# A change to a kernel

A Trainium2 kernel in raw Bass. Each change is traced through the code before it is run; then its result is given, and at the end why.

## The inputs

From the reference program:

~~~python
kernel_name = 'mk_prb_d1_jaxref_r8_3da866'
~~~

The reference program's inputs, by name, type and shape:

~~~text
L0_attn_x: float32 [16, 256, 128]
L0_attn_in_proj_w: float32 [4, 384, 128]
L0_attn_in_proj_b: float32 [4, 384]
L0_attn_out_proj_w: float32 [4, 128, 128]
L0_attn_out_proj_b: float32 [4, 128]
L0_attn_ffn1_w: float32 [4, 512, 128]
L0_attn_ffn1_b: float32 [4, 512]
L0_attn_ffn2_w: float32 [4, 128, 512]
L0_attn_ffn2_b: float32 [4, 128]
L0_attn_ln1_w: float32 [4, 128]
L0_attn_ln1_b: float32 [4, 128]
L0_attn_ln2_w: float32 [4, 128]
L0_attn_ln2_b: float32 [4, 128]
L0_attn_final_w: float32 [128]
L0_attn_final_b: float32 [128]
L0_ffn_router_prob: float32 [4, 256, 4]
L0_ffn_norm_w: float32 [128]
L0_ffn_norm_b: float32 [128]
L0_ffn_q_w: float32 [128, 128]
L0_ffn_q_b: float32 [128]
L0_ffn_k_w: float32 [128, 128]
L0_ffn_k_b: float32 [128]
L0_ffn_v_w: float32 [128, 128]
L0_ffn_v_b: float32 [128]
L0_ffn_o_w: float32 [128, 128]
L0_ffn_o_b: float32 [128]
~~~

## The kernel

This version passes the check below. Parts that the changes do not touch are left out, as marked.

~~~python
from contextlib import ExitStack
import numpy as np
import concourse.bass as bass
from concourse import mybir
F32 = mybir.dt.float32
F32R = mybir.dt.float32r
BF16 = mybir.dt.bfloat16
ALU = mybir.AluOpType
ACT = mybir.ActivationFunctionType
AX = mybir.AxisListType
P = 128
BATCH, T, D = 16, 256, 128
NT = T // P
LAYERS, FF = 4, 512
NF = FF // P
EPS = 1e-5
GROUPS = 4
CH = D // GROUPS
COPIES = 3
PARTS = ((0, 0, 1), (0, 1, 0))
ALIBI_ROW = 96
MAX_ROW = 127
MASKED = -1e30
QUARTER = BATCH // 4
OT_BANK = 2
A_Q, A_K, A_V, A_BV, A_BQ, A_BK, A_LNW, A_LNB, A_COLS = 0, 128, 256, 384, 512, 513, 514, 515, 516
C_O, C_BO, C_W1, C_W2, C_B2, C_LNW, C_LNB, C_B1, C_COLS = 0, 128, 256, 768, 1280, 1408, 1409, 1410, 1414
CF_COLS = 256
class Plan:
    def __init__(self, name, heads, causal, feed_forward, rounds):
        self.name, self.heads, self.causal, self.feed_forward, self.rounds = name, heads, causal, feed_forward, rounds
        self.dh = D // heads
        self.hg = heads // GROUPS
        self.scale = float(np.float32((self.dh if causal else D) ** -0.5))
        self.max_chunks = NT * self.hg // 2
        self.exp_chunks = 3 if causal else 2
        self.slot = 16 if causal else 32
        self.stack_dmas = self.hg + 1
        self.units = 2 * rounds
    def slot_steps(self, s, last_layer):
        def at(names, unit):
            return [(name, unit) for name in names.split()]
# ... lines 43 to 50 left out
        after = [
            at("v v+", s + 1) + at("xt", s + 2),
            at("xt+", s + 2) + at("op", s - 1),
            at("op+", s - 1) + at("qk", s + 2),
            [("pv", s, 0)] + at("qk+", s + 2),
            at("end", s - 2) if last_layer else [],
            at("xn2", s - 1) if ff else [],
# ... lines 58 to 60 left out
            at("negt negt+", s + 1) + [("pv", s, 2)]]
        for k in range(2, 3 * GROUPS):
            g, ch = divmod(k, 3)
            if ch < self.exp_chunks:
# ... lines 65 to 68 left out
        out += at("f1 f1+", s - 1) if ff else []
        out += [("pv", s, GROUPS - 1)] + at("pv+", s) + at("stack+", s + 2)
        return out + (at("store", s - 2) if last_layer else [])
    def steps(self, n, last_layer=False):
        for step, off, *g in self.slot_steps(0, last_layer) + self.slot_steps(1, last_layer):
            u = 2 * n + off
            if not isinstance(n, int) or 0 <= u < self.units:
                yield step, u, off % 2, n + off // 2, g, off
EXPERT = Plan("F", 8, False, False, BATCH // 2)
FIRST_END = (LAYERS - 1) * BATCH // 2 + 1
ENCODER = Plan("L", 16, True, True, LAYERS * BATCH // 2)
class Semaphores:
    def __init__(self, sem, name):
        self.a_stats = sem(f"{name}_a_stats")
        self.a_mv = sem(f"{name}_a_mv")
        self.a_eps = sem(f"{name}_a_eps")
        self.a_rstd = sem(f"{name}_a_rstd")
        self.a_xn = sem(f"{name}_a_xn")
        self.a_xt = sem(f"{name}_a_xt")
        self.a_xnt = sem(f"{name}_a_xnt")
        self.a_mask = sem(f"{name}_a_mask")
        self.a_qk = sem(f"{name}_a_qk")
        self.a_v = sem(f"{name}_a_v")
        self.a_y = sem(f"{name}_a_y")
        self.a_hi = sem(f"{name}_a_hi")
        self.a_lo = sem(f"{name}_a_lo")
        self.a_vst = sem(f"{name}_a_vst")
        self.b_max = sem(f"{name}_b_max")
        self.b_red = sem(f"{name}_b_red")
        self.b_nt = sem(f"{name}_b_nt")
        self.b_negt = sem(f"{name}_b_negt")
        self.b_s = sem(f"{name}_b_s")
        self.b_exp = sem(f"{name}_b_exp")
        self.b_pv = sem(f"{name}_b_pv")
        self.c_ost = sem(f"{name}_c_ost")
        self.c_ot = sem(f"{name}_c_ot")
        self.c_rec = sem(f"{name}_c_rec")
        self.c_attn = sem(f"{name}_c_attn")
        self.c_at = sem(f"{name}_c_at")
# ... lines 108 to 123 left out
        self.c_done = sem(f"{name}_c_done")
        self.wa = sem(f"{name}_wa")
        self.wc = sem(f"{name}_wc")
        self.wa_ok = sem(f"{name}_wa_ok")
        self.wc_ok = sem(f"{name}_wc_ok")
        self.parts = [sem(f"{name}_parts{s}") for s in range(2)]
        self.lo_parts = [sem(f"{name}_lo_parts{s}") for s in range(2)]
        self.stk = [sem(f"{name}_stk{s}") for s in range(2)]
        self.nmax = [sem(f"{name}_nmax{s}") for s in range(2)]
def wait_past(eng, sem, value):
    if isinstance(value, int) and value <= 0:
        return
    eng.wait_ge(sem, value)
def settle(eng, passed):
    eng.sem_inc(passed, 1)
def rounds_of(eng, plan, body):
    body(-1)
    body(0)
    body(1)
    with eng.Fori(2, plan.rounds - 1) as n:
        body(n)
    body(plan.rounds - 1)
    body(plan.rounds)
def encoder_rounds(eng, body):
    body(-1)
    body(0)
    body(1)
    with eng.Fori(2, FIRST_END) as n:
        body(n)
    with eng.Fori(FIRST_END, ENCODER.rounds - 1) as n:
        body(n, last_layer=True)
    body(ENCODER.rounds - 1, last_layer=True)
    body(ENCODER.rounds, last_layer=True)
def build(nc, x_in, wa_l, wc_l, wa_f, wc_f, fin_w, rows_q, rows_k, rows_kf, seg_in, seg_out, out):
    with ExitStack() as ctx:
        def sb(name, shape, dt=F32):
            return ctx.enter_context(nc.sbuf_tensor(name, shape, dt))
        def ps(name, shape):
            return ctx.enter_context(nc.psum_tensor(name, shape, F32))
        def sem(name):
            return ctx.enter_context(nc.semaphore(name))
        state = sb("state", [P, BATCH, NT, D])
        rest = sb("rest", [P, BATCH, NT, D])
        wa = {"F": sb("wa_f", [P, A_COLS]), "L": sb("wa_l", [P, A_COLS])}
        wc = {"F": sb("wc_f", [P, CF_COLS]), "L": sb("wc_l", [P, C_COLS])}
        fin = sb("fin", [P, 2, D])
        seg_rows = sb("seg_rows", [P, T])
        seg_cols = sb("seg_cols", [P, NT, D])
        qbd = {"L": sb("qbd_l", [P, 2, ENCODER.heads, T], F32R), "F": sb("qbd_f", [P, 2, EXPERT.heads, T], F32R)}
        kst = {"L": sb("kst_l", [P, 2, GROUPS, T], F32R), "F": sb("kst_f", [P, 2, GROUPS, T], F32R)}
        probs = sb("probs", [P, GROUPS, 3, 512])
        vst = {"L": sb("vst_l", [P, 2, NT, 2, 8, 32]), "F": sb("vst_f", [P, 2, NT, 1, 8, 32])}
        stats = sb("stats", [P, 3, 2, NT, 6])
        mv = sb("mv", [P, 3, 2, NT, 2])
        veps = sb("veps", [P, 3, 2, NT])
        rstd = sb("rstd", [P, 3, 2, NT])
        stats_all = sb("stats_all", [P, BATCH * NT, 6])
        mv_all = sb("mv_all", [P, BATCH * NT, 2])
        veps_all = sb("veps_all", [P, BATCH * NT])
        rstd_all = sb("rstd_all", [P, BATCH * NT])
        half = sb("half", [P, BATCH * NT])
        xn = sb("xn", [P, 2, 2, NT, D])
        xnt = sb("xnt", [P, 2, 2, T])
        y = sb("y", [P, 2, 2 * T])
        hi = sb("hi", [P, 2, 2 * T], F32R)
        lo = sb("lo", [P, 2, 2 * T], F32R)
        negm = sb("negm", [P, 2, NT, 16])
        negt = sb("negt", [16, 2, NT, P], F32R)
        ost = sb("ost", [P, 2, 2, T])
        rec = sb("rec", [P, 2, 32])
        attn = sb("attn", [P, 2, NT, D])
        attnt = sb("attnt", [P, 2, T])
        xb = sb("xb", [P, 2, NT, D])
        xb2 = sb("xb2", [P, 2, NT, D])
        tmp = sb("tmp", [P, 2, NT, D])
        hid = sb("hid", [P, 2, NF, T])
        fo = sb("fo", [P, 2, NT, D])
        ident = sb("ident", [P, P])
        identb = sb("identb", [P, P], BF16)
# ... lines 203 to 206 left out
        split = {p.name: nc.dram_tensor(f"split_{p.name}", [2, 2, p.hg, COPIES, p.dh, GROUPS * T], F32,
                                        kind="Internal").ap() for p in (EXPERT, ENCODER)}
        dense = [ps("dense0", [P, 512]), ps("dense1", [P, 512])]
        mxp = ps("mxp", [P, 3, 512])
        exp_ps = ps("exp_ps", [P, 2, 512])
# ... lines 212 to 232 left out
        s_store = [sem(f"s_store{s}") for s in range(2)]
        passed_dve, passed_pool, passed_sp = sem("passed_dve"), sem("passed_pool"), sem("passed_sp")
        S = {p.name: Semaphores(sem, p.name) for p in (EXPERT, ENCODER)}
        in_rows = probs[ALIBI_ROW:P, :, :, :].rearrange("p a b c -> p (a b c)")
        k_row, q_row = GROUPS * T, ENCODER.heads * T
        constant = [in_rows[:, 0:k_row], in_rows[:, k_row:2 * k_row], in_rows[:, 2 * k_row:2 * k_row + q_row]]
        block = ctx.enter_context(nc.Block())
        @block.sync
        def _(sp):
            xv = x_in.rearrange("b (t p) d -> p b t d", p=P)
            for k in range(4):
                sp.dma_start(rest[:, 4 * k:4 * k + 4, :, :], xv[:, 4 * k:4 * k + 4, :, :]).then_inc(s_x[k], 16)
            for dst, src in ((wa["F"], wa_f), (wc["F"], wc_f), (fin, fin_w), (seg_rows, seg_in), (seg_cols, seg_out)):
                sp.dma_start(dst[:], src).then_inc(s_w, 16)
            for dst, src in zip(constant, (rows_kf, rows_k, rows_q)):
                sp.dma_start(dst, src).then_inc(s_rows, 16)
            def keep_parts(plan, q, u, r, s):
                wait_past(sp, q.stk[s], 16 * plan.stack_dmas * r)
                settle(sp, passed_sp)
                sp.wait_ge(q.a_hi, u + 1)
                for qk in range(2):
                    for copy in range(COPIES):
                        if PARTS[qk][copy] == 0:
                            dst = split[plan.name][s, qk, :, copy].rearrange("i d (g t) -> i (d g) t", t=T)
                            sp.dma_start(dst, hi[:, s, qk * T:(qk + 1) * T].bitcast(F32)).then_inc(q.parts[s], 16)
            def stack_queries_and_keys(plan, q, u, r, s):
                sc = split[plan.name][s]
                sp.wait_ge(q.parts[s], 16 * 4 * (r + 1))
                settle(sp, passed_sp)
                sp.wait_ge(q.lo_parts[s], 16 * 2 * (r + 1))
                settle(sp, passed_sp)
                wait_past(sp, q.b_s, plan.exp_chunks * GROUPS * (u - 1))
                settle(sp, passed_sp)
                rows = COPIES * plan.dh
                sp.dma_start(kst[plan.name][0:plan.hg * rows, s, :, :].bitcast(F32),
                             sc[1].rearrange("i c d (g t) -> (i c d) g t", t=T)).then_inc(q.stk[s], 16)
                qd = qbd[plan.name][:, s].bitcast(F32).rearrange("p (g i) t -> p g i t", g=GROUPS)
                for i in range(plan.hg):
                    sp.dma_start(qd[i * rows:(i + 1) * rows, :, i, :],
                                 sc[0, i].rearrange("c d (g t) -> (c d) g t", t=T)).then_inc(q.stk[s], 16)
            def share(plan, q, step, u, s, r):
                if step == "qk+":
                    keep_parts(plan, q, u, r, s)
                elif step == "stack+":
                    stack_queries_and_keys(plan, q, u, r, s)
                elif step == "negt+":
                    sp.wait_ge(q.b_negt, u + 1)
                    sp.dma_start(qbd[plan.name][MAX_ROW:MAX_ROW + 1, s, :, :].bitcast(F32),
                                 negt[0:plan.heads, s, :, :].bitcast(F32)).then_inc(q.nmax[s], 16)
            def expert_round(n):
                for step, u, s, r, *_ in EXPERT.steps(n):
                    share(EXPERT, S["F"], step, u, s, r)
            rounds_of(sp, EXPERT, expert_round)
            q, per = S["L"], BATCH // 2
            sp.dma_start(wa["L"][:], wa_l[0]).then_inc(q.wa, 16)
            sp.wait_ge(S["F"].c_done, BATCH)
            sp.wait_ge(q.wa, 16)
            def load_a(layer):
                sp.wait_ge(q.a_vst, BATCH * layer)
                settle(sp, passed_sp)
                sp.dma_start(wa["L"][:], wa_l[layer]).then_inc(q.wa, 16)
                sp.wait_ge(q.wa, 16 * (layer + 1))
                settle(sp, passed_sp)
            def load_c(layer):
                sp.wait_ge(q.c_done, BATCH * (layer + 1))
                settle(sp, passed_sp)
                sp.dma_start(wc["L"][:], wc_l[layer]).then_inc(q.wc, 16)
                sp.wait_ge(q.wc, 16 * (layer + 1))
                settle(sp, passed_sp)
# ... lines 302 to 318 left out
            def layer_rounds(layer, last=False):
                with sp.Fori(1, per - 1) as j:
                    encoder_round(per * layer + j, last_layer=last)
                encoder_round(per * layer + per - 1, last_of=None if last else layer, last_layer=last)
# ... lines 323 to 337 left out
        def _(pool):
# ... lines 339 to 353 left out
            def inverse_deviation_of_quarter(k, count):
                rows_ = slice(k * QUARTER * NT, (k + 1) * QUARTER * NT)
                pool.wait_ge(s_mv, count)
                pool.tensor_scalar(veps_all[:, rows_], mv_all[:, rows_, 1], EPS, None, ALU.add).then_inc(s_eps, 1)
                pool.wait_ge(s_eps, count)
                pool.tensor_tensor(rstd_all[:, rows_], veps_all[:, rows_], half[:, rows_], ALU.pow).then_inc(s_rstd, 1)
            def inverse_deviation(q, stage, u, s):
                k = "AC".index(stage)
                ready, eps, done = (q.a_mv, q.a_eps, q.a_rstd) if stage == "A" else (q.c_mv, q.c_eps, q.c_rstd)
                pool.wait_ge(ready, u + 1)
                settle(pool, passed_pool)
                pool.tensor_scalar(veps[:, k, s, :], mv[:, k, s, :, 1], EPS, None, ALU.add).then_inc(eps, 1)
                pool.wait_ge(eps, u + 1)
                pool.tensor_tensor(rstd[:, k, s, :], veps[:, k, s, :], half[:, 0:NT], ALU.pow).then_inc(done, 1)
            def steps(plan, n, last_layer=False):
                q = S[plan.name]
                for step, u, s, r, g, _ in plan.steps(n, last_layer):
                    if step == "ln":
                        inverse_deviation(q, "A", u, s)
                    elif step == "end":
                        b = u - (LAYERS - 1) * BATCH
                        pool.wait_ge(s_end_mv, b + 1)
                        settle(pool, passed_pool)
                        pool.tensor_scalar(veps[:, 2, s, :], mv[:, 2, s, :, 1], EPS, None, ALU.add).then_inc(s_end_eps, 1)
                        pool.wait_ge(s_end_eps, b + 1)
                        settle(pool, passed_pool)
                        pool.tensor_tensor(rstd[:, 2, s, :], veps[:, 2, s, :], half[:, 0:NT], ALU.pow)\
                            .then_inc(s_end_rstd, 1)
                        bias = fin[:, 1, :].unsqueeze(1).to_broadcast([P, NT, D])
                        pool.tensor_tensor(rest[:, b, :, :], rest[:, b, :, :], bias, ALU.add).then_inc(s_end_rest, 1)
                    elif step == "end+":
                        b = u - (LAYERS - 1) * BATCH
                        weight = fin[:, 0, :].unsqueeze(1).to_broadcast([P, NT, D])
                        pool.wait_ge(s_end_norm, b + 1)
                        settle(pool, passed_pool)
                        pool.tensor_tensor(tmp[:, s, :, :], tmp[:, s, :, :], weight, ALU.mult).then_inc(s_end_scaled, 1)
                        pool.wait_ge(s_end_scaled, b + 1)
                        pool.wait_ge(s_end_rest, b + 1)
                        pool.wait_ge(s_store[s], 16 * (b // 2 + 1))
                        settle(pool, passed_pool)
                        pool.tensor_tensor(fo[:, s, :, :], tmp[:, s, :, :], rest[:, b, :, :], ALU.add).then_inc(s_final, 1)
                    elif step == "qk+":
                        pool.wait_ge(q.a_hi, u + 1)
                        wait_past(pool, q.lo_parts[s], 16 * 2 * r)
                        pool.tensor_tensor(lo[:, s, :], y[:, s, :], hi[:, s, :].bitcast(F32), ALU.subtract)\
                            .then_inc(q.a_lo, 1)
                        wait_past(pool, q.stk[s], 16 * plan.stack_dmas * r)
                        pool.wait_ge(q.a_lo, u + 1)
                        settle(pool, passed_pool)
                        for qk in range(2):
                            dst = split[plan.name][s, qk, :, PARTS[qk].index(1)].rearrange("i d (g t) -> i (d g) t", t=T)
                            pool.dma_start(dst, lo[:, s, qk * T:(qk + 1) * T].bitcast(F32)).then_inc(q.lo_parts[s], 16)
                    elif step == "op":
                        if plan.causal:
                            bt = u % BATCH
                            pool.wait_ge(q.c_done, u + 1)
                            pool.wait_ge(q.wc_ok, u + 1)
                            wait_past(pool, q.c_add, u - 1)
                            settle(pool, passed_pool)
                            for t in range(NT):
                                last = pool.tensor_tensor(xb[:, s, t, :], state[:, bt, t, :], wc["L"][:, C_BO:C_BO + D], ALU.add)
                            last.then_inc(q.c_xb, 1)
                        else:
                            pool.wait_ge(s_norm, u + 1)
                            wait_past(pool, q.c_done, u - 1)
                            settle(pool, passed_pool)
                            pool.tensor_tensor(xb[:, s, :, :], state[:, u, :, :], rest[:, u, :, :], ALU.add)\
                                .then_inc(q.c_xb, 1)
                    elif step == "op+" and plan.feed_forward:
                        inverse_deviation(q, "C", u, s)
                        wait_past(pool, q.c_done, BATCH + u - 1)
                        settle(pool, passed_pool)
                        for t in range(NT):
                            last = pool.tensor_tensor(xb2[:, s, t, :], state[:, u % BATCH, t, :], wc["L"][:, C_B2:C_B2 + D], ALU.add)
                        last.then_inc(q.c_xb2, 1)
            pool.memset(qbd["F"][:].bitcast(F32), 0.0).then_inc(s_zero, 1)
# ... lines 430 to 445 left out
        def _(dve):
            dve.memset(qbd["L"][0:ALIBI_ROW, :, :, :].bitcast(F32), 0.0).then_inc(s_initv, 1)
            def statistics_of_quarter(source, k, count):
                rows_ = range(k * QUARTER * NT, (k + 1) * QUARTER * NT)
                for r in rows_:
                    last = dve.bn_stats(stats_all[:, r, :], source[:, r // NT, r % NT, :])
                last.then_inc(s_stats, 1)
                dve.wait_ge(s_stats, count)
                settle(dve, passed_dve)
                for r in rows_:
                    last = dve.bn_aggr(mv_all[:, r, :], stats_all[:, r, :])
                last.then_inc(s_mv, 1)
            def first_norm(k):
                dve.wait_ge(s_rstd, k + 1)
                for b in range(k * QUARTER, (k + 1) * QUARTER):
                    for t in range(NT):
                        r = b * NT + t
                        last = dve.tensor_scalar(state[:, b, t, :], rest[:, b, t, :], mv_all[:, r, 0:1],
                                                 rstd_all[:, r:r + 1], ALU.subtract, ALU.mult)
                    last.then_inc(s_norm, 1)
            for k in range(4):
                dve.wait_ge(s_x[k], 16)
                settle(dve, passed_dve)
                statistics_of_quarter(rest, k, k + 1)
                if k:
# ... lines 471 to 473 left out
            def statistics(q, stage, u, s, source):
                k = "AC".index(stage)
                done, ready = (q.a_stats, q.a_mv) if stage == "A" else (q.c_stats, q.c_mv)
                settle(dve, passed_dve)
                for t in range(NT):
                    last = dve.bn_stats(stats[:, k, s, t, :], source[:, t, :])
                last.then_inc(done, 1)
                dve.wait_ge(done, u + 1)
                settle(dve, passed_dve)
                for t in range(NT):
                    last = dve.bn_aggr(mv[:, k, s, t, :], stats[:, k, s, t, :])
                last.then_inc(ready, 1)
            def normalise(q, stage, u, s, source):
                k = "AC".index(stage)
                rstd_ready, used, done = (q.a_rstd, q.a_xt, q.a_xn) if stage == "A" else (q.c_rstd, q.c_xt2, q.c_xn2)
                dve.wait_ge(rstd_ready, u + 1)
                wait_past(dve, used, u - 1)
                for t in range(NT):
                    last = dve.tensor_scalar(xn[:, k, s, t, :], source[:, t, :], mv[:, k, s, t, 0:1],
                                             rstd[:, k, s, t:t + 1], ALU.subtract, ALU.mult)
                last.then_inc(done, 1)
            def high_parts(q, u, r, s):
                dve.wait_ge(q.a_y, 2 * (u + 1))
                wait_past(dve, q.parts[s], 16 * 4 * r)
                dve.tensor_copy(hi[:, s, :], y[:, s, :]).then_inc(q.a_hi, 1)
            def place_values(plan, q, u, s):
                dve.wait_ge(q.a_v, u + 1)
                wait_past(dve, q.b_pv, GROUPS * (u - 1))
                bias = wa[plan.name][:, A_BV:A_BV + D]
                halves = 2 if plan.causal else 1
                for h in range(halves):
                    width = D // halves
                    for t in range(NT):
                        i0 = dense[0][:, t * D + h * width:t * D + (h + 1) * width].rearrange("p (h d) -> p h d", d=plan.dh)
                        i1 = bias[:, h * width:(h + 1) * width].rearrange("p (h d) -> p h d", d=plan.dh)
                        o = vst[plan.name][:, s, t, h, :, plan.slot * h:plan.slot * h + plan.dh]
                        last = dve.tensor_tensor(o, i0, i1, ALU.add)
                last.then_inc(q.a_vst, 1)
            def maxima(plan, q, u, s, g, ch):
                c = plan.max_chunks * (GROUPS * u + g) + ch
                qt, pair = ch % NT, ch // NT
                dve.wait_ge(q.b_max, c + 1)
                if g == 0 and ch == 0:
                    wait_past(dve, q.b_nt, u - 1)
                keys = P if plan.causal and qt == 0 else T
                h0 = plan.hg * g + 2 * pair
                dve.tensor_reduce(negm[:, s, qt, h0:h0 + 2],
                                  mxp[:, (plan.max_chunks * g + ch) % 3, :].rearrange("p (h t) -> p h t", h=2)[:, :, 0:keys],
                                  AX.X, ALU.max, negate=True).then_inc(q.b_red, 1)
            def divide_by_sums(plan, q, u, s):
                slots = P // plan.slot * 4
                v = mxp[:, OT_BANK, :].rearrange("p (a c) -> p a c", c=plan.slot)
                dve.wait_ge(q.c_ot, u + 1)
                dve.reciprocal(rec[:, s, 0:slots], v[:, :, plan.dh]).then_inc(q.c_rec, 1)
                dve.wait_ge(q.c_rec, u + 1)
                wait_past(dve, q.c_at, u - 1)
                r = rec[:, s, 0:slots].unsqueeze(2).to_broadcast([P, slots, plan.dh])
                o = attn[:, s, :, :].rearrange("p t (a d) -> p (t a) d", d=plan.dh)
                dve.tensor_tensor(o, v[:, :, 0:plan.dh], r, ALU.mult).then_inc(q.c_attn, 1)
            def steps(plan, n, last_layer=False):
                q = S[plan.name]
                for step, u, s, r, g, _ in plan.steps(n, last_layer):
                    bt = u % BATCH if plan.causal else u
                    if step == "ln":
                        if plan.causal:
                            dve.wait_ge(q.c_done, u + 1)
                        else:
                            dve.wait_ge(s_norm, u + 1)
                        statistics(q, "A", u, s, state[:, bt])
                    elif step == "xn":
                        normalise(q, "A", u, s, state[:, bt])
                    elif step == "xt+" and not plan.causal:
                        dve.wait_ge(q.a_xnt, u + 1)
                        dve.tensor_tensor(xnt[:, 0, s, :], xnt[:, 0, s, :], seg_rows[:], ALU.mult).then_inc(q.a_mask, 1)
                    elif step == "qk+":
                        high_parts(q, u, r, s)
                    elif step == "v+":
                        place_values(plan, q, u, s)
                    elif step == "max":
                        maxima(plan, q, u, s, *g)
                    elif step == "negt+":
                        dve.wait_ge(q.b_nt, u + 1)
                        wait_past(dve, q.nmax[s], 16 * r)
                        dve.tensor_copy(negt[0:plan.heads, s, :, :],
                                        dense[1][0:plan.heads, 0:T].rearrange("p (t c) -> p t c", t=NT))\
                           .then_inc(q.b_negt, 1)
                    elif step == "pv+":
                        dve.wait_ge(q.b_pv, GROUPS * (u + 1))
                        wait_past(dve, q.c_ot, u - 1)
                        dve.tensor_copy(ost[:, s, :, :].rearrange("p r t -> p (r t)"), pvp[:, :]).then_inc(q.c_ost, 1)
                    elif step == "ot+":
                        divide_by_sums(plan, q, u, s)
                    elif step == "at+" and not plan.causal:
                        dve.wait_ge(q.c_at, u + 1)
                        wait_past(dve, q.c_op, u - 1)
                        dve.tensor_tensor(attnt[:, s, :], dense[1][:, 0:T], seg_rows[:], ALU.mult).then_inc(q.c_attnt, 1)
                    elif step == "op+":
                        projected = dense[0][:, 0:T].rearrange("p (t d) -> p t d", t=NT)
                        dve.wait_ge(q.c_op, u + 1)
                        if plan.feed_forward:
                            dve.wait_ge(q.c_xb, u + 1)
                            dve.tensor_tensor(state[:, bt, :, :], projected, xb[:, s, :, :], ALU.add).then_inc(q.c_add, 1)
                            dve.wait_ge(q.c_add, u + 1)
                            statistics(q, "C", u, s, state[:, bt])
                        else:
                            bias = wc["F"][:, C_BO:C_BO + D].unsqueeze(1).to_broadcast([P, NT, D])
                            dve.tensor_tensor(tmp[:, s, :, :], projected, bias, ALU.add).then_inc(q.c_add, 1)
                            dve.wait_ge(q.c_add, u + 1)
                            dve.tensor_tensor(tmp[:, s, :, :], tmp[:, s, :, :], seg_cols[:], ALU.mult).then_inc(q.c_add2, 1)
                            dve.wait_ge(q.c_add2, u + 1)
                            dve.wait_ge(q.c_xb, u + 1)
                            dve.tensor_tensor(rest[:, bt, :, :], tmp[:, s, :, :], xb[:, s, :, :], ALU.add).then_inc(q.c_done, 1)
                    elif step == "end":
                        b = u - (LAYERS - 1) * BATCH
                        dve.wait_ge(q.c_done, BATCH + u + 1)
                        settle(dve, passed_dve)
                        for t in range(NT):
                            last = dve.bn_stats(stats[:, 2, s, t, :], state[:, b, t, :])
# ... lines 592 to 597 left out
                    elif step == "end+":
# ... lines 599 to 601 left out
                        for t in range(NT):
                            last = dve.tensor_scalar(tmp[:, s, t, :], state[:, b, t, :], mv[:, 2, s, t, 0:1],
                                                     rstd[:, 2, s, t:t + 1], ALU.subtract, ALU.mult)
                        last.then_inc(s_end_norm, 1)
                    elif step == "xn2":
                        normalise(q, "C", u, s, state[:, bt])
                    elif step == "f2+":
                        dve.wait_ge(q.c_f2, u + 1)
                        dve.wait_ge(q.c_xb2, u + 1)
                        dve.tensor_tensor(state[:, bt, :, :], dense[0][:, 0:T].rearrange("p (t d) -> p t d", t=NT),
                                          xb2[:, s, :, :], ALU.add).then_inc(q.c_done, 1)
            rounds_of(dve, EXPERT, lambda n: steps(EXPERT, n))
            dve.wait_ge(S["F"].c_done, BATCH)
# ... lines 615 to 617 left out
        def _(act):
            act.wait_ge(s_rows, 16 * 3)
            for s in range(2):
                for stack, source in zip((kst["F"], kst["L"], qbd["L"]), constant):
                    act.activation(stack[ALIBI_ROW:P, s, :, :].rearrange("p h t -> p (h t)"), source, ACT.Copy)                       .then_inc(s_rounded, 1)
            act.wait_ge(s_w, 16 * 5)
            def steps(plan, n):
                q = S[plan.name]
                for step, u, s, r, g, _ in plan.steps(n):
                    if step == "xt+":
                        w = wa[plan.name]
                        act.wait_ge(q.a_xt, u + 1)
                        wait_past(act, q.a_v, u - 1)
                        act.activation(xnt[:, 0, s, :], dense[1][:, 0:T], ACT.Identity, bias=w[:, A_LNB:A_LNB + 1],
                                       scale=w[:, A_LNW:A_LNW + 1]).then_inc(q.a_xnt, 1)
                    elif step == "qk+":
                        w = wa[plan.name]
                        act.wait_ge(q.a_qk, u + 1)
                        wait_past(act, q.a_lo, u - 1)
                        for k, col in enumerate((A_BQ, A_BK)):
                            act.activation(y[:, s, k * T:(k + 1) * T], dense[1][:, k * T:(k + 1) * T], ACT.Identity,
                                           bias=w[:, col:col + 1]).then_inc(q.a_y, 1)
                    elif step == "exp":
                        G, ch = GROUPS * u + g[0], g[1]
                        if ch == 0:
                            wait_past(act, q.b_pv, G - GROUPS + 1)
                        act.wait_ge(q.b_s, plan.exp_chunks * G + ch + 1)
                        act.activation(probs[:, g[0], ch, :], exp_ps[:, (plan.exp_chunks * g[0] + ch) % 2, :], ACT.Exp,
                                       scale=plan.scale).then_inc(q.b_exp, 1)
                    elif step == "at+" and plan.causal:
                        act.wait_ge(q.c_at, u + 1)
                        wait_past(act, q.c_op, u - 1)
                        act.activation(attnt[:, s, :], dense[1][:, 0:T], ACT.Copy).then_inc(q.c_attnt, 1)
                    elif step == "xt2+":
                        w = wc["L"]
                        act.wait_ge(q.c_xt2, u + 1)
                        wait_past(act, q.c_f1, 2 * (u - 1))
                        act.activation(xnt[:, 1, s, :], dense[0][:, 0:T], ACT.Identity, bias=w[:, C_LNB:C_LNB + 1],
                                       scale=w[:, C_LNW:C_LNW + 1]).then_inc(q.c_xn2t, 1)
                    elif step == "f1+":
                        wait_past(act, q.c_f2, u - 1)
                        for f in range(NF):
                            if f % 2 == 0:
                                act.wait_ge(q.c_f1, 2 * u + f // 2 + 1)
                            act.activation(hid[:, s, f, :], dense[f // 2][:, (f % 2) * T:(f % 2 + 1) * T], ACT.Gelu,
                                           bias=wc["L"][:, C_B1 + f:C_B1 + f + 1]).then_inc(q.c_gelu, 1)
            rounds_of(act, EXPERT, lambda n: steps(EXPERT, n))
            act.wait_ge(S["F"].c_done, BATCH)
            rounds_of(act, ENCODER, lambda n: steps(ENCODER, n))
        @block.tensor
        def _(pe):
            def transposes(out_bank, sources, done):
                for k, src in enumerate(sources):
                    width = src.shape[0]
                    last = pe.transpose(out_bank[0:src.shape[1], k * width:(k + 1) * width], src, ident[:, :])
                last.then_inc(done, 1)
            def steps(plan, n, read):
                q = S[plan.name]
                def dense_job(bank, sem, count, unit_offset):
                    if read[bank] is not None:
                        before, per_round, constant = read[bank]
                        pe.wait_ge(before, per_round * n + constant)
                    read[bank] = (sem, 2 * count, count * (unit_offset + 1))
                for step, u, s, r, g, off in plan.steps(n):
                    if step == "xt":
                        if plan.causal:
                            pe.wait_ge(q.wa_ok, n + 2)
                        pe.wait_ge(q.a_xn, u + 1)
                        dense_job(1, q.a_xnt, 1, off)
                        transposes(dense[1], [xn[:, 0, s, t, :] for t in range(NT)], q.a_xt)
                    elif step == "qk":
                        w = wa[plan.name]
                        pe.wait_ge(q.a_xnt if plan.causal else q.a_mask, u + 1)
                        dense_job(1, q.a_y, 2, off)
                        for k, col in enumerate((A_Q, A_K)):
                            last = pe.matmul(dense[1][:, k * T:(k + 1) * T], w[:, col:col + D], xnt[:, 0, s, :],
                                             start=True, stop=True)
                        last.then_inc(q.a_qk, 1)
                    elif step == "v":
                        w = wa[plan.name]
                        dense_job(0, q.a_vst, 1, off)
                        for t in range(NT):
                            last = pe.matmul(dense[0][:, t * D:(t + 1) * D], xnt[:, 0, s, t * P:(t + 1) * P],
                                             w[:, A_V:A_V + D], start=True, stop=True)
                        last.then_inc(q.a_v, 1)
                    elif step == "max":
                        ch = g[1]
                        if g == [0, 0]:
                            pe.wait_ge(q.stk[s], 16 * plan.stack_dmas * (r + 1))
                        k_unit = plan.max_chunks * g[0] + ch
                        bank = k_unit % 3
                        if k_unit >= 3:
                            pe.wait_ge(q.b_red, plan.max_chunks * GROUPS * u + k_unit - 2)
                        if k_unit == OT_BANK:
                            wait_past(pe, q.c_attn, u - 1)
                        qt, pair = ch % NT, ch // NT
                        for k in range(2):
                            h = plan.hg * g[0] + 2 * pair + k
                            last = pe.matmul(mxp[:, bank, k * T:(k + 1) * T],
                                             qbd[plan.name][0:MAX_ROW, s, h, qt * P:(qt + 1) * P],
# ... lines 718 to 724 left out
                    elif step == "negt":
                        pe.wait_ge(q.b_red, GROUPS * plan.max_chunks * (u + 1))
                        dense_job(1, q.b_negt, 1, off)
                        transposes(dense[1], [negm[:, s, t, 0:plan.heads] for t in range(NT)], q.b_nt)
                    elif step == "exp":
                        ch, h0 = g[1], plan.hg * g[0]
                        if g == [0, 0]:
                            pe.wait_ge(q.nmax[s], 16 * (r + 1))
                        bank = (plan.exp_chunks * g[0] + ch) % 2
                        wait_past(pe, q.b_exp, plan.exp_chunks * (GROUPS * u + g[0]) + ch - 1)
                        if not plan.causal:
                            kt, rhs = ch, qbd["F"][:, s, h0:h0 + 2, :]
# ... lines 737 to 748 left out
                    elif step == "pv":
                        G = GROUPS * u + g[0]
# ... lines 751 to 811 left out
            def run(plan):
                read = [None, None]
                def body(n):
                    steps(plan, n, read)
                    for k in range(2):
                        if read[k] is not None:
                            before, per_round, constant = read[k]
                            read[k] = (before, per_round, constant - per_round)
                rounds_of(pe, plan, body)
# ... lines 821 to 827 left out
def constant_rows():
    slopes = (2.0 ** -(2.0 ** -(np.log2(ENCODER.heads) - 3))) ** np.arange(1, ENCODER.heads + 1)
    slopes = slopes.astype(np.float32)
    bias = (slopes[:, None] * np.arange(T, dtype=np.float32)[None] / np.float32(ENCODER.scale)).astype(np.float32)
    high = (bias.view(np.uint32) & np.uint32(0xFFFFF000)).view(np.float32)
    low = bias - high
    n = P - ALIBI_ROW
    rq = np.zeros((n, GROUPS, ENCODER.hg, T), np.float32)
    rk = np.zeros((n, GROUPS, T), np.float32)
    for i in range(ENCODER.hg):
        for part, b in enumerate((high, low)):
            rq[2 * i + part, :, i, :] = 1.0
            rk[2 * i + part] = b[i::ENCODER.hg]
    rk[n - 1] = 1.0
    rkf = np.zeros((n, GROUPS, T), np.float32)
    rkf[n - 1] = 1.0
    return rq.reshape(n, -1), rk.reshape(n, -1), rkf.reshape(n, -1)
def segments():
    experts = 4
    keep = np.arange(D)[:, None] < (D // 2 ** (np.arange(T) // (T // experts)))[None]
    keep = keep.astype(np.float32)
    return keep, np.ascontiguousarray(keep.T.reshape(NT, P, D).transpose(1, 0, 2))
def kernel(**inputs):
    import concourse.bacc as bacc
    from concourse.bass_utils import run_bass_kernel_spmd
    g = {k: np.asarray(v) for k, v in inputs.items()}
    def rows(v):
        return np.broadcast_to(v[None], (P, v.shape[0]))
    head = np.arange(D).reshape(2, 2, 4, ENCODER.dh)
    v_order = head.transpose(1, 0, 2, 3).reshape(-1)
    o_order = head.transpose(0, 2, 1, 3).reshape(-1)
    def by_stack(plan):
        return np.arange(D).reshape(GROUPS, plan.hg, plan.dh).transpose(1, 2, 0).reshape(-1)
    order, order_f = by_stack(ENCODER), by_stack(EXPERT)
    wa, wc = [], []
    for l in range(LAYERS):
        w, b = g["L0_attn_in_proj_w"][l], g["L0_attn_in_proj_b"][l]
        wa.append(np.concatenate([
            w[0:D][order].T, w[D:2 * D][order].T, w[2 * D:][v_order].T, rows(b[2 * D:][v_order]),
            b[0:D][order][:, None], b[D:2 * D][order][:, None], g["L0_attn_ln1_w"][l][:, None], g["L0_attn_ln1_b"][l][:, None]], 1))
        w2 = g["L0_attn_ffn2_w"][l].T.reshape(NF, P, D).transpose(1, 0, 2).reshape(P, -1)
        wc.append(np.concatenate([
            g["L0_attn_out_proj_w"][l].T[o_order], rows(g["L0_attn_out_proj_b"][l]), g["L0_attn_ffn1_w"][l].T, w2,
            rows(g["L0_attn_ffn2_b"][l]), g["L0_attn_ln2_w"][l][:, None], g["L0_attn_ln2_b"][l][:, None],
            g["L0_attn_ffn1_b"][l].reshape(NF, P).T], 1))
    wa_f = np.concatenate([
        g["L0_ffn_q_w"][order_f].T, g["L0_ffn_k_w"][order_f].T, g["L0_ffn_v_w"].T, rows(g["L0_ffn_v_b"]),
        g["L0_ffn_q_b"][order_f][:, None], g["L0_ffn_k_b"][order_f][:, None], g["L0_ffn_norm_w"][:, None], g["L0_ffn_norm_b"][:, None]], 1)
    wc_f = np.concatenate([g["L0_ffn_o_w"].T, rows(g["L0_ffn_o_b"])], 1)
    fin = np.stack([rows(g["L0_attn_final_w"]), rows(g["L0_attn_final_b"])], 1)
    rq, rk, rkf = constant_rows()
    seg_in, seg_out = segments()
    named = {
        "x": g["L0_attn_x"], "wa_l": np.stack(wa), "wc_l": np.stack(wc), "wa_f": wa_f, "wc_f": wc_f, "fin": fin,
        "rows_q": rq, "rows_k": rk, "rows_kf": rkf, "seg_in": seg_in, "seg_out": seg_out}
    nc = bacc.Bacc("TRN2", target_bir_lowering=False, num_devices=1)
    arrays, args = {}, []
    for name, a in named.items():
        a = np.ascontiguousarray(a)
        arrays[f"in_{name}"] = a
        args.append(nc.dram_tensor(f"in_{name}", a.shape, mybir.dt.from_np(a.dtype), kind="ExternalInput").ap())
    result = nc.dram_tensor("out_0", (BATCH, T, D), F32, kind="ExternalOutput").ap()
    build(nc, *args, result)
    r = run_bass_kernel_spmd(nc, [arrays], core_ids=[0])
    return r.results[0]["out_0"]
~~~

## The check

Each version is built for the chip and then run in the instruction-level simulator with its race detector on. The run must end, and the outputs must be finite and agree with the reference within bounds. A version can fail by a data race, a semaphore race, a deadlock, NaN or inf, wrong values, a read of memory that it has not written, or a refusal by the build. The simulator fills memory that was never written with NaN and refuses most reads of bytes that still belong to an earlier tile.

## Change 1, to the kernel above

~~~diff
--- before.py
+++ after.py
@@ -89,7 +89,6 @@
         self.a_mask = sem(f"{name}_a_mask")
         self.a_qk = sem(f"{name}_a_qk")
         self.a_v = sem(f"{name}_a_v")
-        self.a_y = sem(f"{name}_a_y")
         self.a_hi = sem(f"{name}_a_hi")
         self.a_lo = sem(f"{name}_a_lo")
         self.a_vst = sem(f"{name}_a_vst")
@@ -184,7 +183,6 @@
         half = sb("half", [P, BATCH * NT])
         xn = sb("xn", [P, 2, 2, NT, D])
         xnt = sb("xnt", [P, 2, 2, T])
-        y = sb("y", [P, 2, 2 * T])
         hi = sb("hi", [P, 2, 2 * T], F32R)
         lo = sb("lo", [P, 2, 2 * T], F32R)
         negm = sb("negm", [P, 2, NT, 16])
@@ -249,11 +247,11 @@
             def keep_parts(plan, q, u, r, s):
                 wait_past(sp, q.stk[s], 16 * plan.stack_dmas * r)
                 settle(sp, passed_sp)
-                sp.wait_ge(q.a_hi, u + 1)
                 for qk in range(2):
+                    sp.wait_ge(q.a_hi, 2 * u + qk + 1)
                     for copy in range(COPIES):
                         if PARTS[qk][copy] == 0:
-                            dst = split[plan.name][s, qk, :, copy].rearrange("i d (g t) -> i (d g) t", t=T)
+                            dst = split[plan.name][s, qk, :, copy].rearrange("i d (g t) -> (d g) i t", t=T)
                             sp.dma_start(dst, hi[:, s, qk * T:(qk + 1) * T].bitcast(F32)).then_inc(q.parts[s], 16)
             def stack_queries_and_keys(plan, q, u, r, s):
                 sc = split[plan.name][s]
@@ -393,15 +391,12 @@
                         settle(pool, passed_pool)
                         pool.tensor_tensor(fo[:, s, :, :], tmp[:, s, :, :], rest[:, b, :, :], ALU.add).then_inc(s_final, 1)
                     elif step == "qk+":
-                        pool.wait_ge(q.a_hi, u + 1)
-                        wait_past(pool, q.lo_parts[s], 16 * 2 * r)
-                        pool.tensor_tensor(lo[:, s, :], y[:, s, :], hi[:, s, :].bitcast(F32), ALU.subtract)\
-                            .then_inc(q.a_lo, 1)
                         wait_past(pool, q.stk[s], 16 * plan.stack_dmas * r)
-                        pool.wait_ge(q.a_lo, u + 1)
                         settle(pool, passed_pool)
                         for qk in range(2):
-                            dst = split[plan.name][s, qk, :, PARTS[qk].index(1)].rearrange("i d (g t) -> i (d g) t", t=T)
+                            pool.wait_ge(q.a_lo, 2 * u + qk + 1)
+                            settle(pool, passed_pool)
+                            dst = split[plan.name][s, qk, :, PARTS[qk].index(1)].rearrange("i d (g t) -> (d g) i t", t=T)
                             pool.dma_start(dst, lo[:, s, qk * T:(qk + 1) * T].bitcast(F32)).then_inc(q.lo_parts[s], 16)
                     elif step == "op":
                         if plan.causal:
@@ -492,10 +487,14 @@
                     last = dve.tensor_scalar(xn[:, k, s, t, :], source[:, t, :], mv[:, k, s, t, 0:1],
                                              rstd[:, k, s, t:t + 1], ALU.subtract, ALU.mult)
                 last.then_inc(done, 1)
-            def high_parts(q, u, r, s):
-                dve.wait_ge(q.a_y, 2 * (u + 1))
-                wait_past(dve, q.parts[s], 16 * 4 * r)
-                dve.tensor_copy(hi[:, s, :], y[:, s, :]).then_inc(q.a_hi, 1)
+            def low_parts(plan, q, u, r, s):
+                wait_past(dve, q.lo_parts[s], 16 * 2 * r)
+                settle(dve, passed_dve)
+                dve.wait_ge(q.a_hi, 2 * (u + 1))
+                for qk, col in enumerate((A_BQ, A_BK)):
+                    part = slice(qk * T, (qk + 1) * T)
+                    dve.scalar_tensor_tensor(lo[:, s, part], dense[1][:, part], wa[plan.name][:, col:col + 1],
+                                             hi[:, s, part].bitcast(F32), ALU.add, ALU.subtract).then_inc(q.a_lo, 1)
             def place_values(plan, q, u, s):
                 dve.wait_ge(q.a_v, u + 1)
                 wait_past(dve, q.b_pv, GROUPS * (u - 1))
@@ -546,7 +545,7 @@
                         dve.wait_ge(q.a_xnt, u + 1)
                         dve.tensor_tensor(xnt[:, 0, s, :], xnt[:, 0, s, :], seg_rows[:], ALU.mult).then_inc(q.a_mask, 1)
                     elif step == "qk+":
-                        high_parts(q, u, r, s)
+                        low_parts(plan, q, u, r, s)
                     elif step == "v+":
                         place_values(plan, q, u, s)
                     elif step == "max":
@@ -633,10 +632,11 @@
                     elif step == "qk+":
                         w = wa[plan.name]
                         act.wait_ge(q.a_qk, u + 1)
-                        wait_past(act, q.a_lo, u - 1)
+                        wait_past(act, q.a_lo, 2 * (u - 1))
+                        wait_past(act, q.parts[s], 16 * 4 * r)
                         for k, col in enumerate((A_BQ, A_BK)):
-                            act.activation(y[:, s, k * T:(k + 1) * T], dense[1][:, k * T:(k + 1) * T], ACT.Identity,
-                                           bias=w[:, col:col + 1]).then_inc(q.a_y, 1)
+                            act.activation(hi[:, s, k * T:(k + 1) * T], dense[1][:, k * T:(k + 1) * T], ACT.Identity,
+                                           bias=w[:, col:col + 1]).then_inc(q.a_hi, 1)
                     elif step == "exp":
                         G, ch = GROUPS * u + g[0], g[1]
                         if ch == 0:
@@ -688,7 +688,7 @@
                     elif step == "qk":
                         w = wa[plan.name]
                         pe.wait_ge(q.a_xnt if plan.causal else q.a_mask, u + 1)
-                        dense_job(1, q.a_y, 2, off)
+                        dense_job(1, q.a_lo, 2, off)
                         for k, col in enumerate((A_Q, A_K)):
                             last = pe.matmul(dense[1][:, k * T:(k + 1) * T], w[:, col:col + D], xnt[:, 0, s, :],
                                              start=True, stop=True)
@@ -857,7 +857,7 @@
     v_order = head.transpose(1, 0, 2, 3).reshape(-1)
     o_order = head.transpose(0, 2, 1, 3).reshape(-1)
     def by_stack(plan):
-        return np.arange(D).reshape(GROUPS, plan.hg, plan.dh).transpose(1, 2, 0).reshape(-1)
+        return np.arange(D).reshape(GROUPS, plan.hg, plan.dh).transpose(2, 0, 1).reshape(-1)
     order, order_f = by_stack(ENCODER), by_stack(EXPERT)
     wa, wc = [], []
     for l in range(LAYERS):
~~~

### Trace

1. The hunks, in order.
- Semaphore `a_y` and SBUF buffer `y` go.
- `keep_parts`: the `a_hi` wait moves inside the `qk` loop with value `2 * u + qk + 1`. The DRAM destination view becomes `(d g) i t`.
- Pool `qk+`: the subtraction, its `a_hi` wait, the `lo_parts` wait and the `a_lo` wait go. Each lo DMA now waits `a_lo` at `2 * u + qk + 1`.
- DVE: `high_parts` becomes `low_parts`, two `scalar_tensor_tensor` from `dense[1]`, the bias column and `hi` into `lo`.
- ACT `qk+`: writes `hi` instead of `y`, increments `a_hi` twice, waits `a_lo` and `parts[s]`.
- PE `qk`: the bank 1 reader semaphore becomes `a_lo`, count 2.
- Host: `by_stack` transposes (2, 0, 1).

2. Do the new DRAM view and weight order agree? `split[plan.name][s, qk, :, copy]` has dims [hg, dh, 1024]. Stride of d is 1024 elements and of g 256, so (d g) merges to one step of 256. Encoder: hg 4, dh 8, giving [32, 4, 256]; expert: hg 2, dh 16, giving [64, 2, 256]. Both hold 128 rows of 256, as the source does. Source partition p goes to (d, g, i) row major. The host order is `reshape(GROUPS, hg, dh).transpose(2, 0, 1)`, also d, g, i. Encoder p = 5: d 0, g 1, i 1, feature 1*32 + 1*8 + 0 = 40, which is head 5, element 0. It lands at split i = 1, d = 0, g = 1. The reader takes head h = hg*g + i = 5. The q and k columns and both bias columns use the same `order`, so the values agree.

3. Does the DMA mis-address partitions? The Trainium skill's DMA page warns about an SBUF side whose later dims step partitions. The SBUF side is still `hi[:, s, qk * T:(qk + 1) * T]`, with 128 partitions in dim 0; only the DRAM side permutes. Last dims are contiguous, 1 KiB runs. With slowest dims 128 and 32 or 64, sixteen engines divide both, and each share is 8 rows on either side in the same order. The completion increment remains 16. Clean.

4. Is `lo` the same number? ACT gives `hi` = float32r of (x + bias). DVE computes `(dense + bias) - hi`: op0 ADD with the scalar, op1 SUBTRACT with in1, in that operand order. That is y - hi, rounded into F32R `lo` as before. Operands: one PSUM tensor, one SBUF tensor, one fp32 [P, 1] scalar. The one-PSUM-input rule holds, and all start at partition 0, so no quadrant hazard arises. ACT may read PSUM and write SBUF; it already writes F32R in `kst` and `qbd`.

5. Can DVE read `hi` or `dense[1]` too early, or at the same time as ACT? `dve.wait_ge(q.a_hi, 2 * (u + 1))`: u = 0 needs 2, u = 1 needs 4, u = 33 needs 68, u = 63 needs 128. ACT adds exactly two per unit, each on the producing activation. Both ACT reads of bank 1 are therefore complete before DVE touches it, even for the first half. ACT itself waited `a_qk` for u + 1, so the matmuls are covered through it. No collision.

6. Can PE overwrite bank 1 under DVE? `dense_job(1, q.a_lo, 2, off)` records (a_lo, 4, 2*(off + 1)). For round n the next job waits 4n + 2(off + 1), which is 2(u + 1): u = 5, n = 2, off = 1 gives 12. After a body the constant drops by 4, for the next n: 4*3 + 4 - 4 = 12 still. `a_lo` at that value implies ACT's reads too, since DVE waited on `a_hi`.

7. Who protects `hi` from its next writer? Readers are the four hi DMAs and DVE. ACT waits `parts[s]` at 64r; PARTS has two zeros per row, so 4 DMAs times 16 per unit. At u = 2, r = 1: 64, unit 0's four. It also waits `a_lo` at 2(u - 1) = 2, unit 0's pair. At u = 63, r = 31: 1984 and 124. Both readers are covered. The first trips skip through `wait_past`.

8. Who protects `lo`? Readers are two Pool DMAs per unit. DVE waits `lo_parts[s]` at 32r before either write. The Pool wait that was removed moved here with the writer. Pool issues half 0 at `a_lo` 2u + 1 and half 1 at 2u + 2; the DVE writes are the matching disjoint halves. The DRAM slot is guarded by the retained `stk[s]` wait ahead of both Pool DMAs, and by SP's own for the hi copies.

9. Can a DMA semaphore wait be filled by the wrong increments? For `parts[s]`, round r DMAs need `a_hi` at 2u + 1, which ACT gives after passing its 64r wait. SP's own wait for 64(r + 1) precedes its next issue. For `lo_parts[s]`, round r DMAs need `a_lo` at 2u + 1, after DVE's 32r wait. SP's wait for 32(r + 1) precedes the stack DMAs whose `stk` count Pool needs before the next lo DMAs. `a_hi` and `a_lo` each have one in-order incrementer. No ambiguous fill.

10. Does the new read of `wa` race with reloads? DVE now reads columns 512 and 513. `load_a` waits `a_vst` at 16 * layer. In the slot list `qk+` is at s + 2 and `v+` at s + 1, so unit 15's `v+` is one slot after its `qk+`; on DVE the lo operations precede the `a_vst` increment in FIFO order. The new layer's read follows PE's `wa_ok` wait, `a_xt`, `a_xnt`, `a_qk`, `a_hi`. For the expert, ACT's `s_w` wait of 80 comes before `a_hi`. Covered.

11. Crossing from expert to encoder: `hi` and `lo` are shared while the semaphores are new. ACT waits `S["F"].c_done` at 16. Unit 15's result needs `stk`, for which SP waited on both part semaphores; unit 14 likewise. DVE waits the same. Ordered.

12. Is there a cycle? ACT at u needs hi DMAs of u - 2, which need `stk` of u - 4. DVE at u needs lo DMAs of u - 2, issued by Pool after `stk` of u - 4 and `a_lo` of u - 2. PE's next bank 1 job waits for DVE's `qk+`, which needs only ACT's `qk+`; steps ahead of these in each stream depend on earlier PE steps. Every edge goes backwards. Parts of `slot_steps`, `encoder_round` and `steps` are left out, and nothing is assumed from them.

13. Leftovers: no printed line still names `y` or `a_y`. The expressions `2 * u + qk + 1` have the form of the existing `2 * u + f // 2 + 1`. Memory shrinks.

14. No fault found. The riskiest new access is DVE's read of `dense[1]` beside ACT and before PE's next write; `dve.wait_ge(q.a_hi, 2 * (u + 1))` and `dense_job(1, q.a_lo, 2, off)` close it. The forecast is a pass, with a small remainder for left-out lines.

Verdict before the run: it passes the check (chance of passing: 88 in 100).

### Result

The version passed the check. It also gave the right result on a Trainium2 chip.

## Why change 1 passed

A near version failed with a data race:

~~~text
PsumBankConflict: PSUM bank conflict (core 0): DVE READ(dense1) and the earlier Activation READ(dense1) both use PSUM bank 1, partitions 0-31, and nothing orders them: the earlier instruction is Activation instruction #9 and engine DVE is only synchronized with Activation instructions through #8.
Prior Instruction I-3867 : ACT Activation out=[dt.float32r@hi_set+256:[[1024, 128], [1, 256]]] in=[dt.float32@dense1_set+256:[[512, 128], [1, 256]], dt.float32@wa_f_set+513:[[516, 128], [1, 1]], 1, 0] func=ActivationFunctionType.Identity  update:S[F_a_hi]++1
[cut]
~~~

From that version to this one:

~~~diff
--- before.py
+++ after.py
@@ -252,5 +252,5 @@
                     for copy in range(COPIES):
                         if PARTS[qk][copy] == 0:
-                            dst = split[plan.name][s, qk, :, copy].rearrange("i d (g t) -> i (d g) t", t=T)
+                            dst = split[plan.name][s, qk, :, copy].rearrange("i d (g t) -> (d g) i t", t=T)
                             sp.dma_start(dst, hi[:, s, qk * T:(qk + 1) * T].bitcast(F32)).then_inc(q.parts[s], 16)
             def stack_queries_and_keys(plan, q, u, r, s):
@@ -397,5 +397,5 @@
                             pool.wait_ge(q.a_lo, 2 * u + qk + 1)
                             settle(pool, passed_pool)
-                            dst = split[plan.name][s, qk, :, PARTS[qk].index(1)].rearrange("i d (g t) -> i (d g) t", t=T)
+                            dst = split[plan.name][s, qk, :, PARTS[qk].index(1)].rearrange("i d (g t) -> (d g) i t", t=T)
                             pool.dma_start(dst, lo[:, s, qk * T:(qk + 1) * T].bitcast(F32)).then_inc(q.lo_parts[s], 16)
                     elif step == "op":
@@ -491,6 +491,6 @@
                 wait_past(dve, q.lo_parts[s], 16 * 2 * r)
                 settle(dve, passed_dve)
+                dve.wait_ge(q.a_hi, 2 * (u + 1))
                 for qk, col in enumerate((A_BQ, A_BK)):
-                    dve.wait_ge(q.a_hi, 2 * u + qk + 1)
                     part = slice(qk * T, (qk + 1) * T)
                     dve.scalar_tensor_tensor(lo[:, s, part], dense[1][:, part], wa[plan.name][:, col:col + 1],
@@ -858,5 +858,5 @@
     o_order = head.transpose(0, 2, 1, 3).reshape(-1)
     def by_stack(plan):
-        return np.arange(D).reshape(GROUPS, plan.hg, plan.dh).transpose(1, 2, 0).reshape(-1)
+        return np.arange(D).reshape(GROUPS, plan.hg, plan.dh).transpose(2, 0, 1).reshape(-1)
     order, order_f = by_stack(ENCODER), by_stack(EXPERT)
     wa, wc = [], []
~~~

The riskiest place is the new DVE read of `dense[1]` in `low_parts`. In its `qk+` step ACT reads the same bank twice per unit, columns 0 to 255 for q and 256 to 511 for k, adding one to `a_hi` each time. `dve.wait_ge(q.a_hi, 2 * (u + 1))`, placed before the loop, holds both DVE reads until both ACT reads have completed.

The near version waited inside the loop with `2 * u + qk + 1`. For unit 0 the q read then needed only 1, so the k activation could still be reading. The message shows this: Activation instruction #9 reads `dense1_set+256`, and DVE is synchronized only through #8. The columns differ, but bank 1 is shared.

The deciding rule is in the message and on the Trainium skill's PSUM page: two engines must not access one bank and quadrant at once, two reads included. Other bank traffic is held too: `dense_job(1, q.a_lo, 2, off)` makes the next bank 1 matmul or transpose wait for both DVE reads. The two view changes and `by_stack` agree with each other. The near version on a chip is not run; the skill page reports errors and wrong reads for such overlap.

The trace in hindsight. Step 5 decided it: it names the full-unit `a_hi` wait and says both ACT reads are complete "even for the first half". Step 6 says "u = 5, n = 2, off = 1 gives 12"; `qk` occurs only at offsets 2 and 3, so unit 5 is n = 1, off = 3, giving 4*1 + 2*4 = 12, the same value. Step 12 says DVE's `qk+` "needs only ACT's `qk+`"; `low_parts` also waits `lo_parts[s]` for 32r, which the step itself lists earlier. Step 10 rests on `wa_ok`, whose increments are not printed; step 12 leaves omitted schedule lines open. The simulator pass reports no deadlock or race there, and the chip result was right.

To carry over. When a second engine starts reading a PSUM bank that another engine reads in halves, check that its first access waits for every access of the other engine to that bank and quadrant that nothing orders after it, not only the matching half.
